# A change to a kernel

A Trainium2 kernel in Tile. Each change is traced through the code before it is run; then its result is given, and at the end why.

## The inputs

The reference program's inputs, by name, type and shape:

~~~text
L0_attn_a_x: float32 [16, 512, 256]
L0_attn_a_Wq: float32 [256, 256]
L0_attn_a_bq: float32 [256]
L0_attn_a_Wk: float32 [256, 256]
L0_attn_a_bk: float32 [256]
L0_attn_a_Wv: float32 [256, 256]
L0_attn_a_bv: float32 [256]
L0_attn_a_Wo: float32 [256, 256]
L0_attn_a_bo: float32 [256]
L0_attn_b_Wqkv: float32 [256, 768]
L0_attn_b_Wout: float32 [256, 256]
L0_attn_b_bout: float32 [256]
L0_ffn_w_gate: int32 [768, 256]
L0_ffn_w_up: int32 [768, 256]
L0_ffn_w_down: int32 [256, 768]
~~~

## The kernel

This version passes the check below.

~~~python
from contextlib import ExitStack
import concourse.bass as bass
import concourse.tile as tile
from concourse import mybir
from concourse.masks import make_identity
from concourse._compat import with_exitstack
F32 = mybir.dt.float32
I32 = mybir.dt.int32
AF = mybir.ActivationFunctionType
ALU = mybir.AluOpType
AX = mybir.AxisListType
PSUM = bass.MemoryType.PSUM
P = 128
S = 512
D = 256
H = 16
DH = 16
FF = 768
NT = S // P
NC = D // P
NF = FF // P
HALF = 32
NG = 4
WIN = P + 2 * HALF
W = NG + WIN
KC = W // 2
STARTS = [min(max(P * t - HALF, 0), S - WIN) for t in range(NT)]
SCALE = 0.25
DEQUANT = 1.0 / 127.0
EPS = 1e-5
MASKED = -1.0e30
C_PAR = 0
C_HEAD = C_PAR + 2
C_PERM = C_HEAD + 8
C_COS = C_PERM + P
C_SIN = C_COS + S
C_MASK = C_SIN + S
C_ALL = C_MASK + NT * W
G_MASK = 0
G_DIAG = G_MASK + NT * W
G_SEL = G_DIAG + D
G_ALL = G_SEL + NG
U = 64
NU = S // U
KP = HALF + S + HALF
B_SLOTS = 150.0
SWAP = [i ^ 1 for i in range(32)]
@with_exitstack
def kernel_body(
    ctx: ExitStack,
    tc: tile.TileContext,
    x: bass.AP,
    wq: bass.AP,
    wk: bass.AP,
    wv: bass.AP,
    wo: bass.AP,
    bqk: bass.AP,
    bv: bass.AP,
    bo: bass.AP,
    wqkv: bass.AP,
    wout: bass.AP,
    bout: bass.AP,
    w_gate: bass.AP,
    w_up: bass.AP,
    w_down: bass.AP,
    c_all: bass.AP,
    c_glob: bass.AP,
    c_spread: bass.AP,
    out: bass.AP,
):
    nc = tc.nc
    B = x.shape[0]
    const = ctx.enter_context(tc.tile_pool(name="const", bufs=1))
    xpool = ctx.enter_context(tc.tile_pool(name="xpool", bufs=3))
    w1 = ctx.enter_context(tc.tile_pool(name="w1", bufs=1))
    w2 = ctx.enter_context(tc.tile_pool(name="w2", bufs=2))
    w3 = ctx.enter_context(tc.tile_pool(name="w3", bufs=3))
    ps_s = ctx.enter_context(tc.tile_pool(name="ps_s", bufs=1, space=PSUM))
    ps_y = ctx.enter_context(tc.tile_pool(name="ps_y", bufs=1, space=PSUM))
    ps_u = ctx.enter_context(tc.tile_pool(name="ps_u", bufs=3, space=PSUM))
    def load_x(b):
        t = xpool.tile([P, NT, D], F32, tag="x", name=f"x_{b}")
        nc.sync.dma_start(t, x[b].rearrange("(t p) d -> p t d", p=P))
        return t
    x_next = load_x(0)
    ident = const.tile([P, P], F32, tag="ident", name="ident")
    make_identity(nc, ident)
    masks = const.tile([P, C_PERM], F32, tag="masks", name="masks")
    nc.scalar.dma_start(masks, c_all[:, 0:C_PERM])
    perm = w1.tile([P, P], F32, tag="db", name="perm")
    nc.scalar.dma_start(perm, c_all[:, C_PERM : C_PERM + P])
    cos = const.tile([P, S], F32, tag="cos", name="cos")
    nc.scalar.dma_start(cos, c_all[:, C_COS : C_COS + S])
    sins = const.tile([P, S], F32, tag="sins", name="sins")
    nc.scalar.dma_start(sins, c_all[:, C_SIN : C_SIN + S])
    cglob = const.tile([H * NG, G_ALL - G_DIAG], F32, tag="cglob", name="cglob")
    nc.scalar.dma_start(cglob, c_glob[:, G_DIAG:G_ALL])
    par_mask = masks[:, C_PAR : C_PAR + 2]
    head_mask = masks[:, C_HEAD : C_HEAD + 8]
    g_diag = cglob[:, 0:D]
    g_sel = cglob[:, D : D + NG]
    def load_w(ap, name, n=NC):
        t = const.tile([P, n, ap.shape[1]], F32, tag=name, name=name)
        nc.sync.dma_start(t, ap.rearrange("(c p) e -> p c e", p=P))
        return t
    wq_sb = load_w(wq, "wq_sb")
    wk_sb = load_w(wk, "wk_sb")
    wv_sb = load_w(wv, "wv_sb")
    wo_sb = load_w(wo, "wo_sb")
    bqk_sb = const.tile([P, 2, NC], F32, tag="bqk_sb", name="bqk_sb")
    nc.scalar.dma_start(bqk_sb, bqk)
    bv_sb = const.tile([P, NC], F32, tag="bv_sb", name="bv_sb")
    nc.scalar.dma_start(bv_sb, bv.rearrange("(c p) -> p c", p=P))
    bias_sb = {}
    for name, ap in (("bo", bo), ("bout", bout)):
        t = const.tile([P, D], F32, tag=name, name=name)
        nc.scalar.dma_start(t, ap.partition_broadcast(P))
        bias_sb[name] = t
    sign = const.tile([P, 1], F32, tag="sign", name="sign")
    nc.vector.tensor_reduce(sign, perm, AX.X, ALU.add, negate=True)
    nc.vector.tensor_scalar(sins, sins, sign, None, ALU.mult)
    mask3 = const.tile([P, 3, P], F32, tag="mask3", name="mask3")
    nc.gpsimd.memset(mask3, 0.0)
    for i in range(2):
        rows = mask3[U * i : U * i + U]
        for low in (True, False):
            nc.gpsimd.affine_select(
                out=rows,
                in_=rows,
                pattern=[[0, 3], [1 if low else -1, P]],
                compare_op=ALU.is_ge,
                fill=MASKED,
                base=0 if low else 2 * HALF,
                channel_multiplier=-1 if low else 1,
            )
    nc.gpsimd.memset(mask3[0:U, 0, 0 : HALF + NG], MASKED)
    nc.gpsimd.memset(mask3[U:P, 2, P - HALF : P], MASKED)
    def dequant(ap, name, n, by):
        raw = w1.tile([P, n, ap.shape[1]], I32, tag="ht", name=f"raw_{name}")
        nc.sync.dma_start(raw, ap.rearrange("(c p) e -> p c e", p=P))
        t = const.tile([P, n, ap.shape[1]], F32, tag=name, name=name)
        nc.vector.tensor_scalar(t, raw, by, None, ALU.mult)
        return t
    wg_sb = dequant(w_gate, "wg_sb", NC, DEQUANT)
    wu_sb = dequant(w_up, "wu_sb", NC, DEQUANT)
    wd_sb = dequant(w_down, "wd_sb", NF, 0.5 * DEQUANT)
    wqkv_sb = load_w(wqkv, "wqkv_sb")
    wout_sb = load_w(wout, "wout_sb")
    neg_half = const.tile([P, NT], F32, tag="neg_half", name="neg_half")
    nc.gpsimd.memset(neg_half, -0.5)
    va = const.tile([P, NT, H // 2, 3, DH], F32, tag="va", name="va")
    vb = const.tile([P, NT, H // 2, 3, DH], F32, tag="vb", name="vb")
    vw = [const.tile([P, NT, H // 2, 3, DH], F32, tag=f"vw{i}", name=f"vw{i}") for i in range(2)]
    kp = const.tile([P, NC, KP], F32, tag="kp", name="kp")
    for t in (va, vb, *vw, kp):
        nc.gpsimd.memset(t, 0.0)
    ps = ps_u.tile([P, S], F32, tag="u", name="ps_bo")
    for kc in range(NC):
        nc.tensor.matmul(
            ps[:, :D],
            bv_sb[:, kc : kc + 1].to_broadcast([P, P]),
            wo_sb[:, kc, :],
            start=(kc == 0),
            stop=(kc == NC - 1),
        )
    nc.vector.tensor_tensor(bias_sb["bo"], bias_sb["bo"], ps[:, :D], ALU.add)
    def layernorm_t(xt, tag):
        stats = w2.tile([P, NT, 6], F32, tag="stats", name=f"stats_{tag}")
        mv = w2.tile([P, NT, 2], F32, tag="mv", name=f"mv_{tag}")
        for t in range(NT):
            nc.vector.bn_stats(stats[:, t, :], xt[:, t, :])
            nc.vector.bn_aggr(mv[:, t, :], stats[:, t, :])
        rstd = w2.tile([P, NT], F32, tag="rstd", name=f"rstd_{tag}")
        nc.gpsimd.tensor_scalar(rstd, mv[:, :, 1], EPS, None, ALU.add)
        nc.gpsimd.tensor_tensor(rstd, rstd, neg_half, ALU.pow)
        xn = w1.tile([P, NT, D], F32, tag="xn", name=f"xn_{tag}")
        for t in range(NT):
            nc.vector.tensor_scalar(
                xn[:, t, :],
                xt[:, t, :],
                mv[:, t, 0:1],
                rstd[:, t : t + 1],
                ALU.subtract,
                ALU.mult,
            )
        xnt = w2.tile([P, NC, S], F32, tag="xnt", name=f"xnt_{tag}")
        for c in range(NC):
            ps = ps_u.tile([P, S], F32, tag="u", name=f"lt_{tag}_{c}")
            for t in range(NT):
                nc.tensor.transpose(
                    ps[:, t * P : (t + 1) * P], xn[:, t, c * P : (c + 1) * P], ident
                )
            if c == 0:
                nc.vector.tensor_copy(xnt[:, c, :], ps)
            else:
                nc.scalar.copy(xnt[:, c, :], ps)
        return xnt
    def add_bias(xt, name):
        nc.gpsimd.tensor_tensor(
            xt, xt, bias_sb[name].unsqueeze(1).to_broadcast([P, NT, D]), ALU.add
        )
    def project_out(xt, t, y_of, w_sb, n, tag):
        po = ps_u.tile([P, S], F32, tag="u", name=f"po_{tag}_{t}")
        for c in range(n):
            nc.tensor.matmul(
                po[:, :D], y_of(c), w_sb[:, c, :], start=(c == 0), stop=(c == n - 1)
            )
        nc.vector.tensor_tensor(xt[:, t, :], xt[:, t, :], po[:, :D], ALU.add)
    def values(dst, xnt, w_sb, lo, tag):
        for t in range(NT):
            ps = ps_u.tile([P, S], F32, tag="u", name=f"psv_{tag}_{t}")
            for kc in range(NC):
                nc.tensor.matmul(
                    ps[:, :D],
                    xnt[:, kc, t * P : (t + 1) * P],
                    w_sb[:, kc, lo : lo + D],
                    start=(kc == 0),
                    stop=(kc == NC - 1),
                )
            src = ps[:, :D].rearrange("p (g two d) -> p g two d", two=2, d=DH)
            if t % 2:
                nc.vector.tensor_copy(dst[:, t, :, 0::2, :], src)
            else:
                nc.scalar.copy(dst[:, t, :, 0::2, :], src)
            yield 0.9
    def channels(xnt, w_sb, lo, tag):
        ps = ps_u.tile([P, S], F32, tag="u", name=f"psc_{tag}")
        for kc in range(NC):
            nc.tensor.matmul(
                ps, w_sb[:, kc, lo : lo + P], xnt[:, kc, :], start=(kc == 0), stop=(kc == NC - 1)
            )
        return ps
    def by_channel(rden, n, pool, tag):
        rdc = pool.tile([P, n, H, DH], F32, tag="xn" if n > 1 else "rdc", name=f"rdc_{tag}")
        nc.gpsimd.tensor_copy(rdc, rden.unsqueeze(3).to_broadcast([P, n, H, DH]))
        return rdc.rearrange("p n h d -> p n (h d)")
    def split_heads(dst, src, oc):
        for par in range(2):
            nc.vector.tensor_scalar(
                dst[:, par, oc, :], src, par_mask[:, par : par + 1], None, ALU.mult
            )
    def window_attention(b, xt):
        xnt = layernorm_t(xt, f"a{b}")
        add_bias(xt, "bo")
        yield 1.0
        q = [w3.tile([P, S], F32, tag="tmp", name=f"q_{b}_{oc}") for oc in range(NC)]
        qp = w1.tile([P, 2, NC, S], F32, tag="qa", name=f"qa_{b}")
        for oc in range(NC):
            ps = channels(xnt, wk_sb, oc * P, f"ka{b}_{oc}")
            nc.scalar.activation(
                kp[:, oc, HALF : HALF + S], ps, AF.Identity, bias=bqk_sb[:, 1, oc : oc + 1]
            )
            ps = channels(xnt, wq_sb, oc * P, f"qa{b}_{oc}")
            nc.scalar.activation(q[oc], ps, AF.Identity, bias=bqk_sb[:, 0, oc : oc + 1])
            split_heads(qp, q[oc], oc)
            yield 3.6
        yield from values(va, xnt, wv_sb, 0, f"a{b}")
        nc.sync.dma_start(vw[0][HALF:P], va[0 : P - HALF])
        nc.sync.dma_start(vw[0][0:HALF, 1:NT], va[P - HALF : P, 0 : NT - 1])
        nc.sync.dma_start(vw[1][0 : P - HALF], va[HALF:P])
        nc.sync.dma_start(vw[1][P - HALF : P, 0 : NT - 1], va[0:HALF, 1:NT])
        kg = w1.tile([P, NC, 8, NG], F32, tag="kg", name=f"kg_{b}")
        for oc in range(NC):
            nc.gpsimd.tensor_tensor(
                kg[:, oc],
                kp[:, oc, HALF : HALF + NG].unsqueeze(1).to_broadcast([P, 8, NG]),
                head_mask.unsqueeze(2).to_broadcast([P, 8, NG]),
                ALU.mult,
            )
        sgp = ps_u.tile([P, NT, H * NG], F32, tag="u", name=f"sgp_{b}")
        for t in range(NT):
            for oc in range(NC):
                nc.tensor.matmul(
                    sgp[:, t, oc * 32 : oc * 32 + 32],
                    q[oc][:, t * P : (t + 1) * P],
                    kg[:, oc],
                    start=True,
                    stop=True,
                )
        sg = w1.tile([P, NT, H, NG], F32, tag="sg", name=f"sg_{b}")
        nc.vector.tensor_copy(sg, sgp.rearrange("p t (h n) -> p t h n", n=NG))
        xg = w1.tile([P, NC, H, NG], F32, tag="xg", name=f"xg_{b}")
        nc.gpsimd.tensor_copy(xg, xnt[:, :, 0:NG].unsqueeze(2).to_broadcast([P, NC, H, NG]))
        vg_ps = ps_u.tile([P, S], F32, tag="u", name=f"vgp_{b}")
        for kc in range(NC):
            nc.tensor.matmul(
                vg_ps[: H * NG, :D],
                xg[:, kc],
                wv_sb[:, kc, :],
                start=(kc == 0),
                stop=(kc == NC - 1),
            )
        vg = w1.tile([H * NG, D], F32, tag="vg", name=f"vg_{b}")
        nc.vector.tensor_tensor(vg, vg_ps[: H * NG, :D], g_diag, ALU.mult)
        yield 1.5
        y_glob = global_queries(b, q)
        yield 3.0
        def scores(t):
            mask = mask3[:, 0 if t == 0 else 2 if t == NT - 1 else 1, :]
            sc = w2.tile([P, NC, 4, 2, P + NG], F32, tag="sc", name=f"sc_{b}_{t}")
            flat = sc.rearrange("p c j two w -> p (c j two) w")
            small = w2.tile([P, 2, H], F32, tag="small", name=f"sm_{b}_{t}")
            rden = w2.tile([P, 1, H], F32, tag="rden_a", name=f"rda_{b}_{t}")
            kept[t] = sc, flat, rden
            nc.vector.tensor_copy(flat[:, :, P:], sg[:, t])
            for jj in (0, 2):
                ps = [
                    ps_u.tile([P, NC, 2, P], F32, tag="u", name=f"sa_{b}_{t}_{jj + i}")
                    for i in range(2)
                ]
                for oc in range(NC):
                    for par in range(2):
                        for half in range(2):
                            for i in range(2):
                                rows = slice(32 * (jj + i), 32 * (jj + i) + 32)
                                u = 2 * t + half
                                nc.tensor.matmul(
                                    ps[i][U * half : U * half + U, oc, par, :],
                                    qp[rows, par, oc, u * U : (u + 1) * U],
                                    kp[rows, oc, u * U : u * U + P],
                                    start=True,
                                    stop=True,
                                )
                for i in range(2):
                    nc.vector.tensor_tensor(
                        sc[:, :, jj + i, :, 0:P],
                        ps[i],
                        mask.unsqueeze(1).unsqueeze(1).to_broadcast([P, NC, 2, P]),
                        ALU.add,
                    )
                for oc in range(NC):
                    part = sc[:, oc, jj : jj + 2].rearrange("p j two w -> p (j two) w")
                    hs = slice(8 * oc + 2 * jj, 8 * oc + 2 * jj + 4)
                    nc.vector.tensor_reduce(small[:, 0, hs], part, AX.X, ALU.max, negate=True)
                    nc.gpsimd.tensor_tensor(
                        part,
                        part,
                        small[:, 0, hs].unsqueeze(2).to_broadcast([P, 4, P + NG]),
                        ALU.add,
                    )
                    nc.scalar.activation(part, part, AF.Exp, scale=SCALE)
                    nc.vector.tensor_reduce(small[:, 1, hs], part, AX.X, ALU.add)
                yield 2.4
            nc.vector.reciprocal(rden[:, 0, :], small[:, 1, :])
        def weighted(t):
            sc, flat, rden = kept.pop(t)
            pg_ps = ps_u.tile([P, S], F32, tag="u", name=f"pgp_{b}_{t}")
            pq = w2.tile([P, H, NG], F32, tag="pq", name=f"pq_{b}_{t}")
            nc.gpsimd.tensor_copy(pq, flat[:, :, P:])
            nc.tensor.transpose(pg_ps[: H * NG, :P], pq.rearrange("p h n -> p (h n)"), ident)
            rdc = by_channel(rden, 1, w1, f"a{b}_{t}")
            for oc in range(NC):
                nc.tensor.transpose(
                    pg_ps[:, (1 + oc) * P : (2 + oc) * P],
                    rdc[:, 0, oc * P : (oc + 1) * P],
                    ident,
                )
            pg = w2.tile([P, 1 + NC, P], F32, tag="pg", name=f"pgs_{b}_{t}")
            nc.vector.tensor_copy(pg[: H * NG, 0, :], pg_ps[: H * NG, :P])
            nc.scalar.copy(pg[:, 1:, :], pg_ps[:, P : 3 * P])
            db = pg[:, 1:, :]
            parts = [(oc, par) for oc in range(NC) for par in range(2)]
            pts = []
            def turn(oc, par):
                ps = ps_u.tile([P, 4, P], F32, tag="u", name=f"tp_{b}_{t}_{oc}_{par}")
                for j in range(4):
                    nc.tensor.transpose(ps[:, j, :], sc[:, oc, j, par, 0:P], ident)
                pt = w3.tile([P, 4, P], F32, tag="pt", name=f"pt_{b}_{t}_{oc}_{par}")
                if par:
                    nc.vector.tensor_copy(pt, ps)
                else:
                    nc.scalar.copy(pt, ps)
                pts.append(pt)
            turn(*parts[0])
            yield 0.8
            y_ps = ps_u.tile([P, NC, P], F32, tag="u", name=f"ya_{b}_{t}")
            for n, (oc, par) in enumerate(parts):
                if n + 1 < len(parts):
                    turn(*parts[n + 1])
                if n == 0:
                    for c in range(NC):
                        nc.tensor.matmul(
                            y_ps[:, c, :],
                            vg[:, c * P : (c + 1) * P],
                            pg[: H * NG, 0, :],
                            start=(c == 0),
                            stop=False,
                            skip_group_check=True,
                        )
                for half in range(2):
                    for j in range(4):
                        nc.tensor.matmul(
                            y_ps[32 * j : 32 * j + 32, oc, U * half : U * half + U],
                            vw[half][:, t, 4 * oc + j, par : par + 2, :],
                            pts[n][:, j, U * half : U * half + U],
                            start=False,
                            stop=True,
                            skip_group_check=True,
                        )
                yield 1.1
            yt = w2.tile([P, NC, P], F32, tag="yta", name=f"yt_{b}_{t}")
            nc.vector.tensor_tensor(yt, y_ps, db, ALU.mult)
            if t == 0:
                nc.scalar.copy(yt[:, :, 0:NG], y_glob)
            kept[t] = yt
        def finish(t):
            yt = kept.pop(t)
            project_out(xt, t, lambda c: yt[:, c, :], wo_sb, NC, f"a{b}")
            yield 0.9
        kept = {}
        yield from scores(0)
        for t in range(NT):
            if t + 1 < NT:
                yield from scores(t + 1)
            yield from weighted(t)
            if t:
                yield from finish(t - 1)
        yield from finish(NT - 1)
    def global_queries(b, q):
        R = H * NG
        qg = w1.tile([P, NC, 8, NG], F32, tag="qg", name=f"qg_{b}")
        ps = ps_u.tile([P, S], F32, tag="u", name=f"gq_{b}")
        for oc in range(NC):
            nc.gpsimd.tensor_tensor(
                qg[:, oc],
                q[oc][:, 0:NG].unsqueeze(1).to_broadcast([P, 8, NG]),
                head_mask.unsqueeze(2).to_broadcast([P, 8, NG]),
                ALU.mult,
            )
            nc.tensor.matmul(
                ps[32 * oc : 32 * oc + 32, :],
                qg[:, oc],
                kp[:, oc, HALF : HALF + S],
                start=True,
                stop=True,
            )
        gp = w3.tile([R, S], F32, tag="tmp", name=f"gp_{b}")
        small = w1.tile([R, 4], F32, tag="gsmall", name=f"gsm_{b}")
        nc.vector.tensor_reduce(small[:, 0:1], ps[:R, :], AX.X, ALU.max)
        nc.vector.tensor_scalar(small[:, 1:2], small[:, 0:1], -SCALE, None, ALU.mult)
        nc.scalar.activation(
            gp, ps[:R, :], AF.Exp, bias=small[:, 1:2], scale=SCALE, accum_out=small[:, 2:3]
        )
        nc.vector.reciprocal(small[:, 3:4], small[:, 2:3])
        tp = ps_u.tile([P, NT, R], F32, tag="u", name=f"tg_{b}")
        for c in range(NT):
            nc.tensor.transpose(tp[:, c, :], gp[:, c * P : (c + 1) * P], ident[:R, :R])
        pg = w1.tile([P, NT, R], F32, tag="pgq", name=f"pgq_{b}")
        nc.scalar.copy(pg, tp)
        og = ps_u.tile([P, S], F32, tag="u", name=f"og_{b}")
        for c in range(NT):
            nc.tensor.matmul(
                og[:R, :D],
                pg[:, c, :],
                va[:, c, :, 0::2, :],
                start=(c == 0),
                stop=(c == NT - 1),
            )
        om = w1.tile([R, D], F32, tag="om", name=f"om_{b}")
        nc.vector.scalar_tensor_tensor(
            om, og[:R, :D], small[:, 3:4], g_diag, ALU.mult, ALU.mult
        )
        yp = ps_u.tile([P, NC, NG], F32, tag="u", name=f"yg_{b}")
        for oc in range(NC):
            nc.tensor.matmul(
                yp[:, oc, :], om[:, oc * P : (oc + 1) * P], g_sel, start=True, stop=True
            )
        yg = w1.tile([P, NC, NG], F32, tag="yg", name=f"ygs_{b}")
        nc.vector.tensor_copy(yg, yp)
        return yg
    def feed_forward(b, xt, tag):
        xnt = layernorm_t(xt, f"{tag}{b}")
        yield 1.0
        ht = w1.tile([P, NF, S], F32, tag="ht", name=f"ht_{tag}{b}")
        for f in range(NF):
            gate = channels(xnt, wg_sb, f * P, f"g{tag}{b}_{f}")
            up = channels(xnt, wu_sb, f * P, f"u{tag}{b}_{f}")
            th = w3.tile([P, S], F32, tag="tmp", name=f"th_{tag}{b}_{f}")
            nc.scalar.activation(th, gate, AF.Tanh, scale=0.5)
            nc.vector.scalar_tensor_tensor(th, th, 1.0, gate, ALU.add, ALU.mult)
            nc.vector.tensor_tensor(ht[:, f, :], th, up, ALU.mult)
            yield 3.5
        for t in range(NT):
            project_out(
                xt, t, lambda c: ht[:, c, t * P : (t + 1) * P], wd_sb, NF, f"{tag}{b}"
            )
            yield 2.6
    def rotary_attention(b, xt):
        xnt = layernorm_t(xt, f"b{b}")
        add_bias(xt, "bout")
        yield 2.0
        yield from values(vb, xnt, wqkv_sb, 2 * D, f"b{b}")
        def rotated(dst, src, tag):
            t1 = w3.tile([P, S], F32, tag="tmpb", name=f"t1_{tag}")
            nc.vector.stream_shuffle(t1, src, SWAP)
            nc.gpsimd.tensor_tensor(dst, src, cos, ALU.mult)
            nc.vector.tensor_tensor(t1, t1, sins, ALU.mult)
            nc.vector.tensor_tensor(dst, dst, t1, ALU.add)
        qp = w1.tile([P, 2, NC, S], F32, tag="qb", name=f"qb_{b}")
        qr = w1.tile([P, 2, NC, S], F32, tag="qr", name=f"qr_{b}")
        kt = w1.tile([P, NC, S], F32, tag="kt", name=f"kt_{b}")
        kr = w1.tile([P, NC, S], F32, tag="kr", name=f"kr_{b}")
        for oc in range(NC):
            qt = w3.tile([P, S], F32, tag="tmpb", name=f"qt_{b}_{oc}")
            qrt = w3.tile([P, S], F32, tag="tmpb", name=f"qrt_{b}_{oc}")
            ps = channels(xnt, wqkv_sb, oc * P, f"qb{b}_{oc}")
            nc.scalar.copy(qt, ps)
            ps = channels(xnt, wqkv_sb, D + oc * P, f"kb{b}_{oc}")
            nc.scalar.copy(kt[:, oc, :], ps)
            split_heads(qp, qt, oc)
            rotated(qrt, qt, f"q{b}_{oc}")
            split_heads(qr, qrt, oc)
            rotated(kr[:, oc, :], kt[:, oc, :], f"k{b}_{oc}")
            yield 6.0
        den = w1.tile([P, NT, H], F32, tag="den", name=f"den_{b}")
        for oc in range(NC):
            for par in range(2):
                for t in range(NT):
                    ps = ps_s.tile([P, 4, S], F32, tag="s", name=f"dn_{b}_{oc}_{par}_{t}")
                    for j in range(4):
                        rows = slice(32 * j, 32 * j + 32)
                        nc.tensor.matmul(
                            ps[:, j, :],
                            qp[rows, par, oc, t * P : (t + 1) * P],
                            kt[rows, oc, :],
                            start=True,
                            stop=True,
                        )
                    for j in range(4):
                        h = 8 * oc + 2 * j + par
                        nc.scalar.activation(
                            ps[:, j, :],
                            ps[:, j, :],
                            AF.Exp,
                            scale=SCALE,
                            accum_out=den[:, t, h : h + 1],
                        )
                    yield 4.6
        rden = w1.tile([P, NT, H], F32, tag="rden", name=f"rden_{b}")
        nc.vector.reciprocal(rden, den)
        db = w1.tile([P, NC, S], F32, tag="db", name=f"db_{b}")
        rdc = by_channel(rden, NT, w1, f"b{b}")
        for oc in range(NC):
            bp = ps_u.tile([P, S], F32, tag="u", name=f"dbp_{b}_{oc}")
            for t in range(NT):
                nc.tensor.transpose(
                    bp[:, t * P : (t + 1) * P], rdc[:, t, oc * P : (oc + 1) * P], ident
                )
            nc.scalar.copy(db[:, oc, :], bp)
        yield 1.0
        yt = db
        for oc in range(NC):
            y_ps = ps_y.tile([P, S], F32, tag="y", name=f"yb_{b}_{oc}")
            for c in range(NT):
                n = S - c * P
                for par in range(2):
                    tag = f"{b}_{oc}_{c}_{par}"
                    ps = ps_s.tile([P, 4, S], F32, tag="s", name=f"nm_{tag}")
                    for j in range(4):
                        rows = slice(32 * j, 32 * j + 32)
                        nc.tensor.matmul(
                            ps[:, j, :n],
                            kr[rows, oc, c * P : (c + 1) * P],
                            qr[rows, par, oc, c * P :],
                            start=True,
                            stop=True,
                        )
                    pt = w2.tile([P, 4, S], F32, tag="ptb", name=f"ptb_{tag}")
                    nc.scalar.activation(pt[:, :, :n], ps[:, :, :n], AF.Exp, scale=SCALE)
                    nc.gpsimd.affine_select(
                        out=pt[:, :, :P],
                        in_=pt[:, :, :P],
                        pattern=[[0, 4], [1, P]],
                        compare_op=ALU.is_ge,
                        fill=0.0,
                        base=0,
                        channel_multiplier=-1,
                    )
                    for j in range(4):
                        rows = slice(32 * j, 32 * j + 32)
                        nc.tensor.matmul(
                            y_ps[rows, c * P :],
                            vb[:, c, 4 * oc + j, par : par + 2, :],
                            pt[:, j, :n],
                            start=(c == 0 and par == 0),
                            stop=(c == NT - 1 and par == 1),
                        )
                    yield 1.0 + 3.4 * n / S
            nc.vector.tensor_tensor(yt[:, oc, :], y_ps, db[:, oc, :], ALU.mult)
        for t in range(NT):
            project_out(
                xt, t, lambda c: yt[:, c, t * P : (t + 1) * P], wout_sb, NC, f"b{b}"
            )
            yield 1.5
    def chain(*parts):
        for p in parts:
            yield from p
    def store(b):
        nc.sync.dma_start(out[b].rearrange("(t p) d -> p t d", p=P), xs[b])
        yield 0.0
    def alone(work):
        return sum(work)
    def side_by_side(first, second, lengths):
        done = [0.0, 0.0]
        streams = [first, second]
        while streams[0] or streams[1]:
            k = 0 if streams[0] and (not streams[1] or done[0] <= done[1]) else 1
            step = next(streams[k], None)
            if step is None:
                streams[k] = None
            else:
                done[k] += step / lengths[k]
    xs = {0: x_next, 1: load_x(1)}
    a_len = alone(window_attention(0, xs[0]))
    f_len = alone(feed_forward(0, xs[0], "f"))
    for b in range(B):
        second, at = [], 0.0
        if b + 1 < B:
            second.append(window_attention(b + 1, xs[b + 1]))
            at += a_len
        if b:
            second += [feed_forward(b - 1, xs[b - 1], "h"), store(b - 1)]
            at += f_len
        if b + 1 < B:
            second.append(feed_forward(b + 1, xs[b + 1], "f"))
            at += f_len
        side_by_side(rotary_attention(b, xs[b]), chain(*second), (B_SLOTS, at))
        if b + 2 < B:
            xs[b + 2] = load_x(b + 2)
    alone(chain(feed_forward(B - 1, xs[B - 1], "h"), store(B - 1)))
def _constants():
    import numpy as np
    p = np.arange(P)
    c_all = np.zeros((P, C_ALL), np.float32)
    for par in range(2):
        c_all[:, C_PAR + par] = (p // DH) % 2 == par
    for h in range(P // DH):
        c_all[:, C_HEAD + h] = p // DH == h
    even = p[p % 2 == 0]
    c_all[even + 1, C_PERM + even] = -1.0
    c_all[even, C_PERM + even + 1] = 1.0
    i = ((p % DH) // 2).astype(np.float32)
    theta = np.power(np.float32(10000.0), np.float32(-2.0) * (i - np.float32(1.0)) / np.float32(DH))
    ang = np.arange(S, dtype=np.float32)[None, :] * theta.astype(np.float32)[:, None]
    c_all[:, C_COS : C_COS + S] = np.cos(ang)
    c_all[:, C_SIN : C_SIN + S] = np.sin(ang)
    c_glob = np.zeros((H * NG, G_ALL), np.float32)
    seen = 0
    for t in range(NT):
        key = STARTS[t] + np.arange(WIN)
        query = P * t + p
        window = np.abs(query[:, None] - key[None, :]) <= HALF
        first = np.broadcast_to(t > 0, (P, NG))
        ok = np.concatenate([first, window | (key < NG)[None, :]], axis=1)
        at = C_MASK + t * W
        c_all[:, at : at + W] = np.where(ok, 0.0, MASKED)
        new = np.concatenate([np.zeros(NG, bool), key >= seen])
        c_glob[:, G_MASK + t * W : G_MASK + (t + 1) * W] = np.where(new, 0.0, MASKED)
        seen = STARTS[t] + WIN
    r = np.arange(H * NG)
    c_glob[:, G_DIAG : G_DIAG + D] = (np.arange(D) // DH)[None, :] == (r // NG)[:, None]
    c_glob[:, G_SEL : G_SEL + NG] = np.arange(NG)[None, :] == (r % NG)[:, None]
    c_spread = (np.arange(D) // DH)[None, :] == np.arange(H)[:, None]
    return c_all, c_glob, c_spread.astype(np.float32)
def kernel(**inputs):
    import numpy as np
    import concourse.bacc as bacc
    from concourse.bass_utils import run_bass_kernel_spmd
    a = {k.removeprefix("L0_"): np.asarray(v) for k, v in inputs.items()}
    c_all, c_glob, c_spread = _constants()
    cols = lambda v: v.reshape(NC, P).T
    sent = {
        "x": a["attn_a_x"],
        "wq": a["attn_a_Wq"].T,
        "wk": a["attn_a_Wk"].T,
        "wv": a["attn_a_Wv"].T,
        "wo": a["attn_a_Wo"].T,
        "bqk": np.stack([cols(a["attn_a_bq"]), cols(a["attn_a_bk"])], axis=1),
        "bv": a["attn_a_bv"],
        "bo": a["attn_a_bo"],
        "wqkv": a["attn_b_Wqkv"],
        "wout": a["attn_b_Wout"],
        "bout": a["attn_b_bout"],
        "w_gate": a["ffn_w_gate"].T,
        "w_up": a["ffn_w_up"].T,
        "w_down": a["ffn_w_down"].T,
        "c_all": c_all,
        "c_glob": c_glob,
        "c_spread": c_spread,
    }
    nc = bacc.Bacc("TRN2", target_bir_lowering=False, num_devices=1)
    arrays, args = {}, []
    for name, v in sent.items():
        v = np.ascontiguousarray(v)
        arrays[f"in_{name}_dram"] = v
        args.append(
            nc.dram_tensor(
                f"in_{name}_dram", v.shape, mybir.dt.from_np(v.dtype), kind="ExternalInput"
            ).ap()
        )
    args.append(
        nc.dram_tensor("out_0_dram", sent["x"].shape, F32, kind="ExternalOutput").ap()
    )
    with tile.TileContext(nc) as tc:
        kernel_body(tc, *args)
    r = run_bass_kernel_spmd(nc, [arrays], core_ids=[0])
    return r.results[0]["out_0_dram"]
~~~

## The check

Each version is built for the chip and then run in the instruction-level simulator with its race detector on. The run must end, and the outputs must be finite and agree with the reference within bounds. A version can fail by a data race, a semaphore race, a deadlock, NaN or inf, wrong values, a read of memory that it has not written, or a refusal by the build. The simulator fills memory that was never written with NaN and refuses most reads of bytes that still belong to an earlier tile. Tile gives a tile its slot at its first write; tiles of one tag take their slots in the order in which the code first writes them, while other ready work may be reordered; a deadlock over slots is found when the kernel is built.

## Change 1, to the kernel above

~~~diff
--- before.py
+++ after.py
@@ -43,7 +43,9 @@
 U = 64
 NU = S // U
 KP = HALF + S + HALF
-B_SLOTS = 150.0
+B_SLOTS = 160.0
+A_WORK = 55.0
+F_WORK = 31.0
 SWAP = [i ^ 1 for i in range(32)]
 @with_exitstack
 def kernel_body(
@@ -164,7 +166,7 @@
             stop=(kc == NC - 1),
         )
     nc.vector.tensor_tensor(bias_sb["bo"], bias_sb["bo"], ps[:, :D], ALU.add)
-    def layernorm_t(xt, tag):
+    def normalize(xt, tag):
         stats = w2.tile([P, NT, 6], F32, tag="stats", name=f"stats_{tag}")
         mv = w2.tile([P, NT, 2], F32, tag="mv", name=f"mv_{tag}")
         for t in range(NT):
@@ -183,6 +185,8 @@
                 ALU.subtract,
                 ALU.mult,
             )
+        return xn
+    def turned(xn, tag):
         xnt = w2.tile([P, NC, S], F32, tag="xnt", name=f"xnt_{tag}")
         for c in range(NC):
             ps = ps_u.tile([P, S], F32, tag="u", name=f"lt_{tag}_{c}")
@@ -230,8 +234,8 @@
                 ps, w_sb[:, kc, lo : lo + P], xnt[:, kc, :], start=(kc == 0), stop=(kc == NC - 1)
             )
         return ps
-    def by_channel(rden, n, pool, tag):
-        rdc = pool.tile([P, n, H, DH], F32, tag="xn" if n > 1 else "rdc", name=f"rdc_{tag}")
+    def by_channel(rden, n, pool, tag, name):
+        rdc = pool.tile([P, n, H, DH], F32, tag=tag, name=name)
         nc.gpsimd.tensor_copy(rdc, rden.unsqueeze(3).to_broadcast([P, n, H, DH]))
         return rdc.rearrange("p n h d -> p n (h d)")
     def split_heads(dst, src, oc):
@@ -239,10 +243,8 @@
             nc.vector.tensor_scalar(
                 dst[:, par, oc, :], src, par_mask[:, par : par + 1], None, ALU.mult
             )
-    def window_attention(b, xt):
-        xnt = layernorm_t(xt, f"a{b}")
+    def window_attention(b, xt, xnt):
         add_bias(xt, "bo")
-        yield 1.0
         q = [w3.tile([P, S], F32, tag="tmp", name=f"q_{b}_{oc}") for oc in range(NC)]
         qp = w1.tile([P, 2, NC, S], F32, tag="qa", name=f"qa_{b}")
         for oc in range(NC):
@@ -292,8 +294,8 @@
             )
         vg = w1.tile([H * NG, D], F32, tag="vg", name=f"vg_{b}")
         nc.vector.tensor_tensor(vg, vg_ps[: H * NG, :D], g_diag, ALU.mult)
-        yield 1.5
-        y_glob = global_queries(b, q)
+        glob = global_queries(b, q)
+        next(glob)
         yield 3.0
         def scores(t):
             mask = mask3[:, 0 if t == 0 else 2 if t == NT - 1 else 1, :]
@@ -342,13 +344,13 @@
                     nc.vector.tensor_reduce(small[:, 1, hs], part, AX.X, ALU.add)
                 yield 2.4
             nc.vector.reciprocal(rden[:, 0, :], small[:, 1, :])
-        def weighted(t):
+        def weighted(t, at_last=None):
             sc, flat, rden = kept.pop(t)
             pg_ps = ps_u.tile([P, S], F32, tag="u", name=f"pgp_{b}_{t}")
             pq = w2.tile([P, H, NG], F32, tag="pq", name=f"pq_{b}_{t}")
             nc.gpsimd.tensor_copy(pq, flat[:, :, P:])
             nc.tensor.transpose(pg_ps[: H * NG, :P], pq.rearrange("p h n -> p (h n)"), ident)
-            rdc = by_channel(rden, 1, w1, f"a{b}_{t}")
+            rdc = by_channel(rden, 1, w1, "rdc", f"rdca_{b}_{t}")
             for oc in range(NC):
                 nc.tensor.transpose(
                     pg_ps[:, (1 + oc) * P : (2 + oc) * P],
@@ -397,11 +399,13 @@
                             stop=True,
                             skip_group_check=True,
                         )
+                if n == 2 and at_last:
+                    at_last()
                 yield 1.1
             yt = w2.tile([P, NC, P], F32, tag="yta", name=f"yt_{b}_{t}")
             nc.vector.tensor_tensor(yt, y_ps, db, ALU.mult)
             if t == 0:
-                nc.scalar.copy(yt[:, :, 0:NG], y_glob)
+                nc.scalar.copy(yt[:, :, 0:NG], kept["glob"])
             kept[t] = yt
         def finish(t):
             yt = kept.pop(t)
@@ -409,9 +413,14 @@
             yield 0.9
         kept = {}
         yield from scores(0)
+        next(glob)
         for t in range(NT):
             if t + 1 < NT:
                 yield from scores(t + 1)
+            if t == 0:
+                next(glob)
+                yield from weighted(0, lambda: kept.update(glob=next(glob)))
+                continue
             yield from weighted(t)
             if t:
                 yield from finish(t - 1)
@@ -442,11 +451,13 @@
             gp, ps[:R, :], AF.Exp, bias=small[:, 1:2], scale=SCALE, accum_out=small[:, 2:3]
         )
         nc.vector.reciprocal(small[:, 3:4], small[:, 2:3])
+        yield
         tp = ps_u.tile([P, NT, R], F32, tag="u", name=f"tg_{b}")
         for c in range(NT):
             nc.tensor.transpose(tp[:, c, :], gp[:, c * P : (c + 1) * P], ident[:R, :R])
         pg = w1.tile([P, NT, R], F32, tag="pgq", name=f"pgq_{b}")
         nc.scalar.copy(pg, tp)
+        yield
         og = ps_u.tile([P, S], F32, tag="u", name=f"og_{b}")
         for c in range(NT):
             nc.tensor.matmul(
@@ -460,6 +471,7 @@
         nc.vector.scalar_tensor_tensor(
             om, og[:R, :D], small[:, 3:4], g_diag, ALU.mult, ALU.mult
         )
+        yield
         yp = ps_u.tile([P, NC, NG], F32, tag="u", name=f"yg_{b}")
         for oc in range(NC):
             nc.tensor.matmul(
@@ -467,26 +479,27 @@
             )
         yg = w1.tile([P, NC, NG], F32, tag="yg", name=f"ygs_{b}")
         nc.vector.tensor_copy(yg, yp)
-        return yg
-    def feed_forward(b, xt, tag):
-        xnt = layernorm_t(xt, f"{tag}{b}")
-        yield 1.0
+        yield yg
+    def feed_forward(b, xt, xnt, tag, between=lambda f: None):
         ht = w1.tile([P, NF, S], F32, tag="ht", name=f"ht_{tag}{b}")
         for f in range(NF):
             gate = channels(xnt, wg_sb, f * P, f"g{tag}{b}_{f}")
-            up = channels(xnt, wu_sb, f * P, f"u{tag}{b}_{f}")
             th = w3.tile([P, S], F32, tag="tmp", name=f"th_{tag}{b}_{f}")
             nc.scalar.activation(th, gate, AF.Tanh, scale=0.5)
             nc.vector.scalar_tensor_tensor(th, th, 1.0, gate, ALU.add, ALU.mult)
+            yield 1.7
+            up = channels(xnt, wu_sb, f * P, f"u{tag}{b}_{f}")
             nc.vector.tensor_tensor(ht[:, f, :], th, up, ALU.mult)
-            yield 3.5
+            between(f)
+            yield 1.7
         for t in range(NT):
             project_out(
                 xt, t, lambda c: ht[:, c, t * P : (t + 1) * P], wd_sb, NF, f"{tag}{b}"
             )
             yield 2.6
-    def rotary_attention(b, xt):
-        xnt = layernorm_t(xt, f"b{b}")
+    def rotary_attention(b, xt, xn):
+        yield 12.0
+        xnt = turned(xn, f"b{b}")
         add_bias(xt, "bout")
         yield 2.0
         yield from values(vb, xnt, wqkv_sb, 2 * D, f"b{b}")
@@ -539,54 +552,68 @@
         rden = w1.tile([P, NT, H], F32, tag="rden", name=f"rden_{b}")
         nc.vector.reciprocal(rden, den)
         db = w1.tile([P, NC, S], F32, tag="db", name=f"db_{b}")
-        rdc = by_channel(rden, NT, w1, f"b{b}")
-        for oc in range(NC):
+        rdc = by_channel(rden, NT, w2, "ptb", f"rdcb_{b}")
+        def turn_den(oc):
             bp = ps_u.tile([P, S], F32, tag="u", name=f"dbp_{b}_{oc}")
             for t in range(NT):
                 nc.tensor.transpose(
                     bp[:, t * P : (t + 1) * P], rdc[:, t, oc * P : (oc + 1) * P], ident
                 )
             nc.scalar.copy(db[:, oc, :], bp)
-        yield 1.0
         yt = db
-        for oc in range(NC):
-            y_ps = ps_y.tile([P, S], F32, tag="y", name=f"yb_{b}_{oc}")
-            for c in range(NT):
-                n = S - c * P
-                for par in range(2):
-                    tag = f"{b}_{oc}_{c}_{par}"
-                    ps = ps_s.tile([P, 4, S], F32, tag="s", name=f"nm_{tag}")
-                    for j in range(4):
-                        rows = slice(32 * j, 32 * j + 32)
-                        nc.tensor.matmul(
-                            ps[:, j, :n],
-                            kr[rows, oc, c * P : (c + 1) * P],
-                            qr[rows, par, oc, c * P :],
-                            start=True,
-                            stop=True,
-                        )
-                    pt = w2.tile([P, 4, S], F32, tag="ptb", name=f"ptb_{tag}")
-                    nc.scalar.activation(pt[:, :, :n], ps[:, :, :n], AF.Exp, scale=SCALE)
-                    nc.gpsimd.affine_select(
-                        out=pt[:, :, :P],
-                        in_=pt[:, :, :P],
-                        pattern=[[0, 4], [1, P]],
-                        compare_op=ALU.is_ge,
-                        fill=0.0,
-                        base=0,
-                        channel_multiplier=-1,
-                    )
-                    for j in range(4):
-                        rows = slice(32 * j, 32 * j + 32)
-                        nc.tensor.matmul(
-                            y_ps[rows, c * P :],
-                            vb[:, c, 4 * oc + j, par : par + 2, :],
-                            pt[:, j, :n],
-                            start=(c == 0 and par == 0),
-                            stop=(c == NT - 1 and par == 1),
-                        )
-                    yield 1.0 + 3.4 * n / S
-            nc.vector.tensor_tensor(yt[:, oc, :], y_ps, db[:, oc, :], ALU.mult)
+        strips = [slice(32 * j, 32 * j + 32) for j in range(4)]
+        y_of = {}
+        def numerators(oc, c, par):
+            n = S - c * P
+            tag = f"{b}_{oc}_{c}_{par}"
+            ps = ps_s.tile([P, 4, S], F32, tag="s", name=f"nm_{tag}")
+            for j, rows in enumerate(strips):
+                nc.tensor.matmul(
+                    ps[:, j, :n],
+                    kr[rows, oc, c * P : (c + 1) * P],
+                    qr[rows, par, oc, c * P :],
+                    start=True,
+                    stop=True,
+                )
+            pt = w2.tile([P, 4, S], F32, tag="ptb", name=f"ptb_{tag}")
+            nc.scalar.activation(pt[:, :, :n], ps[:, :, :n], AF.Exp, scale=SCALE)
+            nc.gpsimd.affine_select(
+                out=pt[:, :, :P],
+                in_=pt[:, :, :P],
+                pattern=[[0, 4], [1, P]],
+                compare_op=ALU.is_ge,
+                fill=0.0,
+                base=0,
+                channel_multiplier=-1,
+            )
+            return pt
+        def products(oc, c, par, pt):
+            n = S - c * P
+            first, last = c == 0 and par == 0, c == NT - 1 and par == 1
+            if first:
+                y_of[oc] = ps_y.tile([P, S], F32, tag="y", name=f"yb_{b}_{oc}")
+            for j, rows in enumerate(strips):
+                nc.tensor.matmul(
+                    y_of[oc][rows, c * P :],
+                    vb[:, c, 4 * oc + j, par : par + 2, :],
+                    pt[:, j, :n],
+                    start=first,
+                    stop=last,
+                )
+            if last:
+                nc.vector.tensor_tensor(yt[:, oc, :], y_of[oc], db[:, oc, :], ALU.mult)
+        groups = [(oc, c, par) for oc in range(NC) for c in range(NT) for par in range(2)]
+        pts = []
+        for i, g in enumerate(groups):
+            if i == 1:
+                turn_den(0)
+                turn_den(1)
+            pts.append(numerators(*g))
+            if i:
+                products(*groups[i - 1], pts[i - 1])
+            yield 1.0 + 3.4 * (S - g[1] * P) / S
+        products(*groups[-1], pts[-1])
+        yield 4.0
         for t in range(NT):
             project_out(
                 xt, t, lambda c: yt[:, c, t * P : (t + 1) * P], wout_sb, NC, f"b{b}"
@@ -599,7 +626,8 @@
         nc.sync.dma_start(out[b].rearrange("(t p) d -> p t d", p=P), xs[b])
         yield 0.0
     def alone(work):
-        return sum(work)
+        for _ in work:
+            pass
     def side_by_side(first, second, lengths):
         done = [0.0, 0.0]
         streams = [first, second]
@@ -611,23 +639,56 @@
             else:
                 done[k] += step / lengths[k]
     xs = {0: x_next, 1: load_x(1)}
-    a_len = alone(window_attention(0, xs[0]))
-    f_len = alone(feed_forward(0, xs[0], "f"))
-    for b in range(B):
-        second, at = [], 0.0
+    xn = {}
+    xnt = {}
+    def norm(stage, b):
+        xn[stage] = normalize(xs[b], f"{stage}{b}")
+    def turn(stage, b):
+        xnt[stage] = turned(xn[stage], f"{stage}{b}")
+    def beside(b):
         if b + 1 < B:
-            second.append(window_attention(b + 1, xs[b + 1]))
-            at += a_len
+            for i, step in enumerate(window_attention(b + 1, xs[b + 1], xnt["a"])):
+                if i == 8 and b:
+                    norm("h", b - 1)
+                if i == 14 and b:
+                    turn("h", b - 1)
+                yield step
+            norm("f", b + 1)
+        elif b:
+            norm("h", b - 1)
+            turn("h", b - 1)
+        def turn_f(f):
+            if f == 4 and b + 1 < B:
+                turn("f", b + 1)
+        def load_a(f):
+            if b + 2 < B and f == 1:
+                norm("a", b + 2)
+            if b + 2 < B and f == 4:
+                turn("a", b + 2)
         if b:
-            second += [feed_forward(b - 1, xs[b - 1], "h"), store(b - 1)]
-            at += f_len
-        if b + 1 < B:
-            second.append(feed_forward(b + 1, xs[b + 1], "f"))
-            at += f_len
-        side_by_side(rotary_attention(b, xs[b]), chain(*second), (B_SLOTS, at))
+            yield from feed_forward(b - 1, xs[b - 1], xnt["h"], "h", turn_f)
+            yield from store(b - 1)
+        elif b + 1 < B:
+            turn("f", b + 1)
         if b + 2 < B:
             xs[b + 2] = load_x(b + 2)
-    alone(chain(feed_forward(B - 1, xs[B - 1], "h"), store(B - 1)))
+        if b + 1 < B:
+            yield from feed_forward(b + 1, xs[b + 1], xnt["f"], "f", load_a)
+    with tc.manual_schedule(engines={mybir.EngineType.PE}):
+        norm("a", 0)
+        turn("a", 0)
+        alone(window_attention(0, xs[0], xnt["a"]))
+        norm("f", 0)
+        turn("f", 0)
+        norm("a", 1)
+        alone(feed_forward(0, xs[0], xnt["f"], "f", lambda f: f == 4 and turn("a", 1)))
+        for b in range(B):
+            norm("b", b)
+            work = (A_WORK + F_WORK if b + 1 < B else 0.0) + (F_WORK if b else 0.0)
+            side_by_side(rotary_attention(b, xs[b], xn["b"]), beside(b), (B_SLOTS, work))
+        norm("h", B - 1)
+        turn("h", B - 1)
+        alone(chain(feed_forward(B - 1, xs[B - 1], xnt["h"], "h"), store(B - 1)))
 def _constants():
     import numpy as np
     p = np.arange(P)
~~~

### Trace

1. The hunks, in order.
 - Constants: `B_SLOTS` becomes 160.0; `A_WORK = 55.0` and `F_WORK = 31.0` are new.
 - `layernorm_t` splits into `normalize` (writes the `w1` tile of tag "xn") and `turned` (tag "xnt" in `w2`, tag "u" in PSUM).
 - `by_channel` takes its tag from the caller: "rdc" in window attention, "ptb" of `w2` in rotary.
 - `window_attention` receives `xnt`. `global_queries` becomes a generator with four yields, driven by `next(glob)`; `weighted(0, ...)` takes the last one.
 - `feed_forward` receives `xnt`, yields between gate and up, and calls `between(f)`.
 - `rotary_attention` receives `xn`, yields 12.0 first and then calls `turned`.
 - The numerator loop is pipelined by one group: tags "s", "ptb", "y".
 - The driver gains `norm`, `turn`, `beside(b)` and `tc.manual_schedule` for the PE.

2. `global_queries`. The first `next` covers the scores, exp and reciprocal. The second covers `tp` and `pg`, the third `og` and `om`, the fourth yields `yg`. The calls are `next(glob)` before `yield 3.0`, one after `scores(0)`, one at t = 0, and one in the lambda at n == 2. That is four, and `kept["glob"]` is set before `yt[:, :, 0:NG]` is written after the loop. `kept` is defined before that lambda. The "tmp" tag holds `q0`, `q1` and `gp` in three slots, and rotary uses "tmpb", so no fourth user waits inside. Closed.

3. "ptb" with two slots. Does `rdcb` block a group? `rdcb` takes one slot and the `pt` of group 0 the other. At i == 1, `turn_den(0)` and `turn_den(1)` read `rdc` before `numerators` of group 1 needs a slot, so that `pt` takes the slot of `rdcb`. Group 2 needs the slot of group 0, whose `products` were written at i == 1. At the last trip (i = 15), `products` of group 14 follows `numerators` of 15, and the final line handles 15. The tile of `rdcb` is 4 KiB per partition, below the 8 KiB of `pt`, so no growth. `db` is written by `turn_den` before the `last` product of oc 0 (group 7). Closed.

4. "y" has one slot. `y_of[1]` is made in `products` of group 8; `y_of[0]` is read by the multiply at the end of `products` of group 7, which is earlier. "s" has one slot, and `numerators(i)` needs only that the exp of group i-1 has read it. Each strip of `y_of` is its own 32-partition quadrant, and its group opens with `start=first` over the whole 512 columns. Closed.

5. "xn" has one slot (`w1`, bufs=1). For this tag it is enough that each `normalize` is followed in code by its `turned` before the next `normalize`. Start: a0 norm and turn, f0 norm and turn, a1 norm, then turn of a1 at f == 4 of the f0 pass. Then `norm("b", 0)`. Good so far.

6. Middle trip, 1 <= b and b + 2 < B. `norm("b", b)` writes `xn_b`. `side_by_side` starts with done = [0, 0], and `done[0] <= done[1]` picks rotary, which only yields 12.0: done[0] = 12/160 = 0.075. The second stream has length 55 + 31 + 31 = 117, so it runs until its sum passes 8.775: 3.6, 7.2, 8.1, 9.0. Rotary then resumes with `turned(xn["b"])`. The next normalize is `norm("h", b - 1)` at i == 8, after that read. `turn("h")` is at i == 14, `norm("f")` at the end of window attention, `turn("f")` at f == 4 of the h pass, `norm("a")` at f == 1 and `turn("a")` at f == 4 of the f pass. Each pair is in order.
 For b = 0 the length is 86 and the threshold 6.45: two window steps, then rotary. `norm("f", 1)` comes far later. Closed for these trips.

7. "xnt" with two slots on the middle trip. The order is a(b+1), b(b), h(b-1), f(b+1), a(b+2). h takes the slot of a(b+1), last read by `xg` before i == 7. f takes the slot of b(b), last read by the rotary channels. a(b+2) takes the slot of h, whose pass is over. No wait runs backwards.

8. Last trip, b = B - 1. `load_x(1)` makes B at least 2, so b >= 1. `norm("b", b)` first writes the only "xn" slot. Stream 0 steps first: `yield 12.0` comes before `xnt = turned(xn, f"b{b}")`, so nothing has read `xn_b`. Now done = [0.075, 0], and `done[0] <= done[1]` is false, so `beside(B - 1)` runs. `b + 1 < B` is false, and `elif b:` executes at once:
 `norm("h", b - 1)`
 `turn("h", b - 1)`
 with no yield before either.

9. Can `xn_h` get a slot? Its first write needs the slot of `xn_b`. That tile is released only after its accessors, and its last ones are the transposes inside `turned(xn_b)`. These are written after the first step of `beside`, so after all of `turn("h")` and after the first gate matmuls of the h pass.

10. Could the scheduler lift the `xn_b` transposes forward? `turned` writes them into tiles `lt_b..` of tag "u" in `ps_u`. The tiles `lt_h..` of the same tag come first in code, and tiles of one tag are first written in code order. The first write of `lt_h..0` is a transpose that reads `xn_h`. The cycle is: `xn_h` waits for the slot of `xn_b`; that waits for the transposes into `lt_b`; those wait for the first write of `lt_h`; that waits for `xn_h`. The printed lines give `manual_schedule(engines={PE})` without its body. If it keeps the PE in code order, that closes the same cycle again, but the tag order alone already suffices.

11. Does another version of the slot exist? `normalize` still has `xn = w1.tile([P, NT, D], F32, tag="xn", ...)` and `w1` stays at bufs=1. Moving the `rdc` of rotary to "ptb" removes one user of "xn" but adds no slot. The suspicion is not closed; it is a cycle.

12. Remaining places. `xs[b + 2] = load_x(b + 2)` follows the store of b - 1, whose slot it takes out of three. `turn_f` and `load_a` are guarded by `b + 1 < B` and `b + 2 < B`. In the f0 pass `f == 4 and turn("a", 1)` calls the turn only there. The operands are those of the old code on the same engines and memories, and SBUF does not grow.

13. Weighing. The slot cycle at b = B - 1 holds for every B >= 2 and on every schedule, since code order of one tag fixes it. No value or race fault was found before it, and the build meets the cycle while allocating slots. The forecast is a deadlock found at build, between `norm("h", B - 2)` and the delayed `turned(xn["b"])`.

Verdict before the run: it deadlocks (chance of passing: 4 in 100).

### Result

The version deadlocked.

~~~text
DeadlockException: Deadlock detected!
Tile xn_h14_22142 (needed by I-22143, InstTensorScalarPtr from kernel.py::180) is waiting for a slot of tag 'xn' of pool 'w1' (bufs=1); all of that tag's slots are held by xn_b15_22124.
If the tiles on a line above must be live at the same time, raise bufs= for their tag or give some of them another tag.
  line 765, in kernel: with tile.TileContext(nc) as tc:
~~~

## Trying a fix

Steps 8 to 10 found this cycle. With b = 15, xn_h14 (kernel.py::180 in the message) wants the single "xn" slot that xn_b15 holds. `beside` must yield past 0.075 × 31 = 2.325 before `norm("h", b - 1)`, so that `turned(xn, f"b{b}")` is written first.

~~~diff
--- before.py
+++ after.py
@@ -656,4 +656,5 @@
             norm("f", b + 1)
         elif b:
+            yield 3.0
             norm("h", b - 1)
             turn("h", b - 1)
~~~

The new step gives done[1] = 3/31 = 0.097 against done[0] = 0.075, so rotary writes its transposes of xn_b15 before `norm("h", 14)`. Two values steps follow before `beside` resumes. For "xnt", b15 takes the slot of h13 and h14 that of f15, both passes over. No tile is added, so space is unchanged. What remains is a fault of the pipelined loop or the manual PE order that the early stop hid; none was found in the printed code. Chance of passing: 90 in 100.

The patched version passed the check.

The run confirms that the yield cures the slot cycle and that the whole version passes the simulated check; the patched version was not run on a chip. For the cure it is enough that `turned(xn, f"b{b}")` is written before `norm("h", b - 1)`; the value 3.0 also puts two `values` steps of rotary before it in code order. Correction: "must yield past" is too strict. `done[0] <= done[1]` lets equality through, and dropping `yield 12.0` on the last trip is another place to mend.

## Why change 1 failed

The trace states both rules: a tile keeps its slot until its last accessor, and tiles of one tag are first written in code order. Before the change, `layernorm_t` normalised and transposed with no yield between, so no other stream could write "xn" between the two.

On a chip. The build stops while the instructions are being ordered, so no program exists and nothing reaches a chip.

On a chip. The build stops while the instructions are being ordered, so no program exists and nothing reaches a chip.

The trace in hindsight. The forecast was right, and by the real cause. Steps 8 to 10 decided it.

Recounted: 12/160 = 0.075; 0.075 × 117 = 8.775 against 3.6, 7.2, 8.1, 9.0; 0.075 × 86 = 6.45; on the last trip 0.075 × 31 = 2.325. All hold.

Step 10 left the body of `manual_schedule` open and did not rest on it. The message confirms the waiting tile and the holder; the rest of the cycle comes from the code and the rule on tag order. The patched version passes with the lines of steps 2 to 7 and 12 kept, which supports those closed checks.

To carry over. When a producer is moved ahead of a yield and its consumer left behind it, in interleaved generators sharing a one-slot tag, step the interleaver by hand on the first, middle and last trips, and check that no other stream writes that tag before the consumer's code is reached. Such a write deadlocks when the consumer is itself ordered behind work that waits for that write, as the order of tag "u" does here. With more slots, count the tiles of the tag whose last accessor is still to come at that point. Include the branch that only the last trip takes.
